# A change to a kernel

A Trainium2 kernel in raw Bass. Each change is traced through the code before it is run; then its result is given, and at the end why.

## The inputs

From the reference program:

~~~python
kernel_name = 'mk_decoder_postln_d2_seqx_r8_3a3897'
~~~

The reference program's inputs, by name, type and shape:

~~~text
x: float32 [32, 128, 128]
ctx_1024: float32 [32, 77, 128]
mask_Bx1x1xS2_if1: int32 [32, 1, 1, 77]
L0_attn_w_q: float32 [16, 64, 128]
L0_attn_w_k: float32 [16, 64, 128]
L0_attn_w_v: float32 [16, 64, 128]
L0_attn_w_o: float32 [128, 1024]
L0_xattn_Wq: float32 [128, 128]
L0_xattn_bq: float32 [128]
L0_xattn_Wk: float32 [128, 128]
L0_xattn_bk: float32 [128]
L0_xattn_Wv: float32 [128, 128]
L0_xattn_bv: float32 [128]
L0_xattn_Wo: float32 [128, 128]
L0_xattn_bo: float32 [128]
L0_xattn_w1: float32 [64, 3]
L0_xattn_b1: float32 [64]
L0_xattn_w2: float32 [64, 64]
L0_xattn_b2: float32 [64]
L0_xattn_w3: float32 [1, 64]
L0_xattn_b3: float32 [1]
L0_ffn_router_w: float32 [8, 128]
L0_ffn_expert_weights: float32 [8, 128, 128]
L1_attn_in_proj_w: float32 [512, 128]
L1_attn_conv_w: float32 [256, 1, 4]
L1_attn_conv_b: float32 [256]
L1_attn_x_proj_w: float32 [96, 256]
L1_attn_dt_proj_w: float32 [256, 64]
L1_attn_dt_proj_b: float32 [256]
L1_attn_A_log: float32 [256, 16]
L1_attn_D: float32 [256]
L1_attn_out_proj_w: float32 [128, 256]
L1_xattn_Wv: float32 [8, 8]
L1_xattn_Wk: float32 [8, 8]
L1_xattn_Wq: float32 [8, 8]
L1_xattn_Wo: float32 [128, 128]
L1_xattn_bo: float32 [128]
L1_ffn_gate_w: float32 [8, 128]
L1_ffn_w1: float32 [8, 128, 128]
L1_ffn_b1: float32 [8, 128]
L1_ffn_w2: float32 [8, 128, 128]
L1_ffn_b2: float32 [8, 128]
L1_ffn_w3: float32 [8, 128, 128]
L1_ffn_b3: float32 [8, 128]
L1_ffn_sw1: float32 [256, 128]
L1_ffn_sw2: float32 [256, 128]
L1_ffn_sw3: float32 [128, 256]
~~~

## The kernel

This version passes the check below. Parts that the changes do not touch are left out, as marked.

~~~python
from contextlib import ExitStack
import concourse.bass as bass
from concourse import mybir
F32 = mybir.dt.float32
BF16 = mybir.dt.bfloat16
I32 = mybir.dt.int32
ALU = mybir.AluOpType
ACT = mybir.ActivationFunctionType
X = mybir.AxisListType.X
P = 128
B = 32
G = 4
NG = B // G
W = G * P
# ... lines 15 to 19 left out
DI, NS, DR, KC = 256, 16, 64, 4
# ... lines 21 to 25 left out
def ones_credit(engine, pairs):
    for semaphore, count in pairs:
        engine.sem_inc(semaphore, count)
# ... lines 29 to 62 left out
def tail_act(c, act, n, bank):
# ... lines 64 to 67 left out
    act.activation(c.yTs[:, :], bank[:, :], ACT.Copy).then_inc(c.yT_copied, 1)
# ... lines 69 to 86 left out
def all_stored(c, sp):
    sp.wait_ge(c.y_stored, (c.n0 + NG) * 16 + 16)
    if not c.last:
        sp.wait_ge(c.yT_stored, (c.n0 + NG) * 16 + 16)
# ... lines 91 to 122 left out
def causal_attention(c, nc, stage):
    n0 = c.n0
    CH = 6
    S = 2 * G
    VARIANCE, RSTD, NORM, TAIL = 1, 2, 2, 4
    sem, bank = c.sem, c.bank
# ... lines 129 to 161 left out
    with nc.Block() as block:
# ... lines 163 to 277 left out
        def _(act):
# ... lines 279 to 299 left out
            def copy_probsT(g, s, half):
# ... lines 301 to 303 left out
                act.activation(probsT[:, half, :, :], probsT_bank[:, :].rearrange("p (m t) -> p m t", m=4),
                               ACT.Copy).then_inc(probsT_copied, 1)
            def copy_outT(g, s):
                act.wait_ge(pv_done, g * S + (s + 1 + 3))
                act.wait_ge(outT_used, g * S + (s + 1))
                act.activation(heads_outT[:, s % 2, :, :], outT_bank[:, :].rearrange("p (m t) -> p m t", m=4),
                               ACT.Copy).then_inc(outT_copied, 1)
# ... lines 311 to 371 left out
def cross_attention(c, nc, stage):
# ... lines 373 to 378 left out
    EXP, TURN, VALUES = (6, 8, 2) if tempered else (1, 3, 1)
    LAST = 10 if tempered else 9
    FRONT = ["k", "q", "v"] if tempered else ["k", "v"]
    SIDE = [["k", "mlp0"], ["mlp1", "mlp2", "mlp3"], ["q", "v"], []] if tempered else [[], ["k"], ["v"], []]
    BIASED, RESIDUAL, NORM, TAIL = ((2, 3), (3, 1), (3, 2), (3, 3)) if tempered else ((1, 2), (2, 0), (2, 1), (2, 3))
    sem, bank = c.sem, c.bank
# ... lines 385 to 397 left out
    ring_bank = [bank(4), bank(5)]
    pv_bank = bank(6)
    ring_done, ring_free = sem(pre + "ring_done"), sem(pre + "ring_free")
# ... lines 401 to 444 left out
    class Body:
# ... lines 446 to 448 left out
        def number(self, name):
            return self.base + self.order.index(name)
# ... lines 451 to 476 left out
    with nc.Block() as block:
        @block.sync
        def _(sp):
# ... lines 480 to 488 left out
            def load_ctx(g):
                if g > 0:
                    sp.wait_ge(ring_free, number_of_v(g - 1) + 3)
# ... lines 492 to 503 left out
            if tempered:
# ... lines 505 to 507 left out
                for g in range(NG):
# ... lines 509 to 511 left out
                    if g + 5 < NG:
# ... lines 513 to 515 left out
            else:
# ... lines 517 to 520 left out
                for g in range(NG):
                    if g + 1 < NG:
# ... lines 523 to 525 left out
                    if g + 3 < NG:
                        load_x(g + 3)
                    if g + 4 < NG:
# ... lines 529 to 531 left out
        def _(pool):
            def spread_keys(i, slot, j):
                pool.wait_ge(scores_done, i + 2)
                pool.tensor_tensor(keys[:, j, :, :], k_sb[:, slot, j, :].unsqueeze(1).broadcast_to([P, HC, SC]),
# ... lines 536 to 543 left out
            def scale(at, j):
                i, slot, own = at.at(j, EXP), (at.k + (j - EXP) // G) % 2, (j - EXP) % G
                pool.wait_ge(pv_done, i + 5)
                pool.tensor_tensor(probs[:, own, :, :], raw[:, slot * G + own, :, :],
                                   inv_t[:, own, :].unsqueeze(2).broadcast_to([P, XH, SC]),
                                   ALU.mult).then_inc(scaled, 1)
            def normalise(i, j):
                pool.wait_ge(sum_inverted, i + 1)
                inverse = row_inv[:, j, :].unsqueeze(2).broadcast_to([P, XH, SC])
                pool.tensor_tensor(probs[:, j, :, :], probs[:, j, :, :], inverse, ALU.mult).then_inc(normed, 1)
            def statistics(g, slot):
# ... lines 555 to 557 left out
                pool.tensor_tensor(qk_heads[:, :, :], qk_sum[:, :].unsqueeze(2).broadcast_to([P, G, XH]),
                                   c.w["head_of"][:, :].unsqueeze(1).broadcast_to([P, G, XH]), ALU.mult)
                pool.drain()
                pool.tensor_tensor(square[:, :, :], square[:, :, :], inv1[:, :, :], ALU.mult).then_inc(feats_ready, 1)
            def add_bias(n):
                pool.wait_ge(c.xs_loaded, (n + 1) * 16)
                pool.tensor_tensor(c.xs[:, :, :], c.xs[:, :, :], w["bo"][:, :].unsqueeze(1).broadcast_to([P, G, P]),
                                   ALU.add).then_inc(xs_biased, 1)
            def first():
                pool.wait_ge(ring_free, FRONT.index("k") + 3)
                for j in range(2):
                    spread_keys(j, 0, j)
            def body(at):
                for j in range(G):
# ... lines 572 to 575 left out
                    if tempered and j == 0 and 1 <= at.k <= NG:
                        statistics(at.g - 1, (at.k - 1) % 2)
                    if there(at.k, j, -2):
                        if j == 2:
                            pool.wait_ge(ring_free, at.number("k") + 3)
                        spread_keys(at.at(j, -2), (at.k + (j + 2) // G) % 2, (j + 2) % G)
                    if there(at.k, j, VALUES):
                        if j == VALUES:
                            pool.wait_ge(ring_free, at.number_before("v") + 3)
                        spread_values(at.at(j, VALUES), (at.k + (j - VALUES) // G) % 2, (j - VALUES) % G)
                    if (n := at.tail(j, BIASED)) is not None:
# ... lines 587 to 589 left out
                    if (n := at.tail(j, RESIDUAL)) is not None:
                        tail_pool(c, pool, n)
            ones_credit(pool, [(keys_done, 5), (v_spread_done, 5)])
# ... lines 593 to 598 left out
        def _(pe):
            def entry(number):
                pe.wait_ge(ring_free, number + 1)
            def scores(at, j):
                i = at.at(j)
                if j == 0:
                    if tempered:
                        pe.wait_ge(ring_free, at.number_before("q") + 3)
# ... lines 607 to 612 left out
                if not tempered:
                    bias = key_bias[:, bass.ds(i, 1), :].broadcast_to([P, HC, SC])
# ... lines 615 to 621 left out
            def project(g, name, number, slot):
                entry(number)
                out = ring_bank[slot]
                if name == "q":
                    pe.wait_ge(c.xTs_loaded, (g + n0 + 1) * 16)
                    last = pe.matmul(out[:, :], w["wq"][:, :], c.xTs[:, :], start=True, stop=True)
                    last.then_inc(ring_done, 1)
                elif name == "v":
# ... lines 630 to 634 left out
                    last.then_inc(ring_done, 1)
                else:
                    pe.wait_ge(c.ctx_loaded, (g + c.ctx0 + 1) * 16)
                    pe.matmul(out[:, 0:G * SC], w["wk"][:, :] if tempered else w_qk[:, :], c.ctxTs[:, :],
                              start=True, stop=True).then_inc(ring_done, 1)
            def temperature_layer(at, layer):
                number = at.number(f"mlp{layer}")
                entry(number)
                out = ring_bank[at.slot(f"mlp{layer}")]
# ... lines 644 to 650 left out
                else:
                    pe.wait_ge(ring_free, at.number(f"mlp{layer - 1}") + 3)
                    rows, weight, source = ((64, w["w1"], feats), (P, w["w2"], hidden1), (P, w["w3"], hidden2))[layer - 1]
                    last = pe.matmul(out[0:rows, 0:G * XH], weight[:, :], source[:, :], start=True, stop=True)
                last.then_inc(ring_done, 1)
            def turn(at, j, k):
# ... lines 657 to 659 left out
                entry(at.number(f"turn{j}_{k}"))
                out = ring_bank[at.slot(f"turn{j}_{k}")]
# ... lines 662 to 664 left out
                last.then_inc(ring_done, 1)
            def times_v(at, j):
                i, slot = at.at(j, TURN + 1), (at.k * G + j - TURN - 1) % (2 * G)
                pe.wait_ge(v_spread_done, i + 6)
                pe.wait_ge(ring_free, (at.number(f"turn{j - 1}_3") if j else at.number_before(f"turn{G - 1}_3")) + 3)
# ... lines 670 to 685 left out
            def first():
                for i, name in enumerate(FRONT):
                    project(0, name, i, i % 2)
            def body(at):
                def side(name):
                    if name.startswith("mlp"):
                        temperature_layer(at, int(name[3:]))
                    else:
                        project(at.g + 1, name, at.number(name), at.slot(name))
                for j in range(G):
                    turns, values = there(at.k, j, TURN), there(at.k, j, TURN + 1)
# ... lines 697 to 701 left out
                    if values:
# ... lines 703 to 711 left out
                    if values:
                        project_out(at, j)
                    if (n := at.tail(j, TAIL)) is not None and not c.last:
                        pe.wait_ge(outT_copied, at.at(j, TURN + 1) + 2 if values else B + 1)
                        if not values:
# ... lines 717 to 725 left out
        def _(act):
# ... lines 727 to 741 left out
            def take(g, p, name, number, slot):
                src = ring_bank[slot]
                act.wait_ge(ring_done, number + 1)
# ... lines 745 to 748 left out
                elif name == "v":
                    act.wait_ge(v_spread_done, g * G + 1)
                    last = act.activation(v_sb[0:SC, p, :], src[0:SC, :], ACT.Copy)
# ... lines 752 to 757 left out
                last.then_inc(ring_free, 1)
            def temperature_layer(at, layer):
                src = ring_bank[at.slot(f"mlp{layer}")]
                act.wait_ge(ring_done, at.number(f"mlp{layer}") + 1)
                out, rows, func, bias = ((feats, 3, ACT.Identity, w["feat_bias"]), (hidden1, 64, ACT.Gelu, w["b1"]),
                                         (hidden2, 64, ACT.Gelu, w["b2"]), (log_t, P, ACT.Identity, w["b3"]))[layer]
                act.activation(out[:, :], src[0:rows, 0:G * XH], func, bias=bias[:, 0:1]).then_inc(ring_free, 1)
# ... lines 765 to 769 left out
            def copy_turn(at, j, k):
                i = at.at(j, TURN)
                act.wait_ge(ring_done, at.number(f"turn{j}_{k}") + 1)
                act.wait_ge(pv_done, i + 7)
                src = ring_bank[at.slot(f"turn{j}_{k}")][0:SC, :].rearrange("p (m t) -> p m t", m=HC)
                act.activation(probsT[0:SC, (j - TURN) % 2, k * HC:(k + 1) * HC, :], src, ACT.Copy).then_inc(ring_free, 1)
            def copy_outT(at, j):
# ... lines 777 to 779 left out
                act.activation(heads_outT[:, (j - TURN - 1) % 2, :], pv_bank[:, 0:P], ACT.Copy).then_inc(outT_copied, 1)
            def first():
                for i, name in enumerate(FRONT):
                    take(0, 0, name, i, i % 2)
            def body(at):
                def side(name):
                    if name.startswith("mlp"):
                        temperature_layer(at, int(name[3:]))
                    else:
                        take(at.g + 1, (at.k + 1) % 2, name, at.number(name), at.slot(name))
                for j in range(G):
                    turns, values = there(at.k, j, TURN), there(at.k, j, TURN + 1)
# ... lines 792 to 796 left out
                    if values:
# ... lines 798 to 808 left out
                    if tempered and j == 1 and 1 <= at.k <= NG:
                        inverse_temperature(at.g - 1)
                    if (n := at.tail(j, TAIL)) is not None:
                        tail_act(c, act, n, pv_bank)
            ones_credit(act, [(ring_free, 2), (outT_copied, 1)])
            if tempered:
                ones_credit(act, [(inv_t_ready, 1)])
            act.wait_ge(zeros_set, 1)
            if not tempered:
                act.wait_ge(w_qk_done, 1)
                act.activation(w_qk[:, :], pv_bank[:, 0:P], ACT.Copy).then_inc(w_qk_copied, 1)
            run(act.Fori, first, body)
        @block.vector
        def _(dve):
            def shift(at, j):
# ... lines 824 to 827 left out
                elif there(at.k, j, G):
                    turned = at.number(f"turn{j - 1}_3") if j else at.number_before(f"turn{G - 1}_3")
                    dve.wait_ge(ring_done, turned + 1)
# ... lines 831 to 836 left out
                dve.tensor_tensor(out.rearrange("p (q m) t -> p q m t", q=NC), score_banks,
                                  largest.unsqueeze(3).broadcast_to([P, NC, HC, SC]), ALU.subtract)\
# ... lines 839 to 843 left out
            def averages(at):
                dve.wait_ge(ring_free, at.number_before("q") + 3)
# ... lines 846 to 852 left out
            def clip(at):
                dve.wait_ge(ring_free, at.number("mlp3") + 3)
# ... lines 855 to 877 left out
            def body(at):
                for j in range(G):
                    if (n := at.tail(j, RESIDUAL)) is not None:
# ... lines 881 to 893 left out
                    if tempered and j == 1 and 1 <= at.k <= NG:
                        clip(at)
                    if (n := at.tail(j, RESIDUAL)) is not None:
                        variance(n)
                    if (n := at.tail(j, NORM)) is not None:
                        tail_dve_norm(c, dve, n)
            ones_credit(dve, [(scores_done, 5), (shift_done, 1), (pv_done, 8), (out_done, 2)])
            if tempered:
                ones_credit(dve, [(sums_done, 2), (scaled, 8), (averaged, 2), (feats_ready, 1)])
# ... lines 903 to 908 left out
def route(c, nc, pre, weight, wT, finish):
    memory = ExitStack()
    sb = stage_memory(nc, memory)
    sem = lambda name: c.sem(pre + name)
# ... lines 913 to 917 left out
    parts = sb(pre + "parts", [P, B, P], BF16)
    logits_done, shift_done, exp_done = sem("logits_done"), sem("shift_done"), sem("exp_done")
    zeros_set, split, turned, copied = sem("zeros_set"), sem("split"), sem("turned"), sem("copied")
    logits = c.bank(0)[:, 0:B * E].rearrange("p (b e) -> p b e", b=B)
    with nc.Block() as block:
        @block.gpsimd
        def _(pool):
            pool.memset(parts[:], 0.0).then_inc(zeros_set, 1)
        @block.tensor
        def _(pe):
            for b in range(B):
                last = pe.matmul(c.bank(0)[:, b * E:(b + 1) * E], c.xT_all[:, b * P:(b + 1) * P], weight[:, :],
# ... lines 930 to 932 left out
            for g in range(NG):
                if g >= 2:
                    pe.wait_ge(copied, g - 1)
                for j in range(G):
                    last = pe.matmul(c.bank(1 + g % 2)[:, j * P:(j + 1) * P], parts[:, g * G + j, :],
# ... lines 938 to 940 left out
        def _(act):
            act.wait_ge(shift_done, 1)
            act.activation(probs[:, :, :], shifted[:, :, :], ACT.Exp).then_inc(exp_done, 1)
            for g in range(NG):
                act.wait_ge(turned, g + 1)
                act.activation(wT[:, g * W:(g + 1) * W], c.bank(1 + g % 2)[:, :], ACT.Copy).then_inc(copied, 1)
        @block.vector
        def _(dve):
# ... lines 949 to 951 left out
            dve.tensor_tensor(shifted[:, :, :], logits, best[:, :].unsqueeze(2).broadcast_to(wide),
# ... lines 953 to 958 left out
            dve.tensor_tensor(probs[:, :, :], probs[:, :, :], inverse[:, :].unsqueeze(2).broadcast_to(wide), ALU.mult)
            dve.drain()
            other = probs[:, :, :].unsqueeze(2).broadcast_to(square)
            own = probs[:, :, :].unsqueeze(3).broadcast_to(square)
# ... lines 963 to 965 left out
            dve.tensor_tensor(equal[:], equal[:], c.w["earlier"][:, :, :].unsqueeze(1).broadcast_to(square), ALU.mult)
# ... lines 967 to 976 left out
            high, mid, low = (parts[:, :, i * 32:i * 32 + E] for i in range(3))
# ... lines 978 to 986 left out
def broadcast_weight(c, pe, out, wT, g, e):
    return pe.matmul(out[:, :], c.part_rows[:, e:e + 1].broadcast_to([P, P]), wT[:, bass.ds(g * W, W)],
                     start=True, stop=True)
def linear_experts(c, nc, stage):
    n0 = c.n0
    sem, bank = c.sem, c.bank
    memory = ExitStack()
    sb = stage_memory(nc, memory)
    R = 4
    wT = sb("e_wT", [P, B * P], BF16)
    bias = sb("e_bias", [P, B])
    scaled = sb("e_scaled", [P, R, W])
    w_done, scaled_done, used = sem("e_w_done"), sem("e_scaled_done"), sem("e_used")
    bias_added = sem("e_bias_added")
    w_bank = [bank(1), bank(2)]
    def finish(dve, probs, chosen, w, top_sum, inverse, scratch):
# ... lines 1003 to 1008 left out
        dve.tensor_tensor(w[:, :, :], w[:, :, :], inverse[:, :].unsqueeze(2).broadcast_to([P, B, E]), ALU.mult)
# ... lines 1010 to 1014 left out
    def run(fori, group, after):
        group(0, None)
        with fori(0, NG - 1) as r:
            group(r + 1, r)
        after(NG - 1)
    with nc.Block() as block:
# ... lines 1021 to 1024 left out
        def _(pool):
            def group(g, tail):
                if tail is not None:
# ... lines 1028 to 1030 left out
        def _(pe):
            def group(g, tail):
                for s in range(E + 2):
# ... lines 1034 to 1039 left out
                    if s >= 2:
                        e = s - 2
                        pe.wait_ge(scaled_done, g * E + (e + 3))
                        for j in range(G):
                            last = pe.matmul(c.y_bank[:, j * P:(j + 1) * P], scaled[:, e % R, j * P:(j + 1) * P],
# ... lines 1045 to 1049 left out
                    if s == 7 and tail is not None:
                        turn(tail)
            def turn(g):
                if not c.last:
                    pe.wait_ge(c.yT_copied, g + n0 + 1)
                tail_pe(c, pe, g + n0, bank(3))
            run(pe.Fori, group, turn)
        @block.scalar
        def _(act):
            def group(g, tail):
                if tail is not None:
                    tail_act(c, act, tail + n0, bank(3))
            run(act.Fori, group, lambda g: tail_act(c, act, g + n0, bank(3)))
        @block.vector
        def _(dve):
            def scale(g, e):
# ... lines 1066 to 1069 left out
                dve.tensor_tensor(scaled[:, e % R, :], w_bank[e % 2][:, :], c.xTs[:, :], ALU.mult)\
                    .then_inc(scaled_done, 1)
            def add_bias(g):
                dve.wait_ge(c.xs_loaded, (g + n0 + 1) * 16)
                dve.tensor_tensor(c.xs[:, :, :], c.xs[:, :, :],
                                  bias[:, bass.ds(g * G, G)].unsqueeze(2).broadcast_to([P, G, P]), ALU.add)\
                    .then_inc(bias_added, 1)
            def variance(g):
                dve.wait_ge(used, g * E + (E + R))
                dve.wait_ge(bias_added, g + 1)
                tail_dve_variance(c, dve, g + n0)
            def group(g, tail):
                scale(g, 0)
                if tail is not None:
                    add_bias(tail)
                scale(g, 1)
                if tail is not None:
                    variance(tail)
                for e in range(2, E):
                    scale(g, e)
                    if e == 4 and tail is not None:
# ... lines 1091 to 1095 left out
            ones_credit(dve, [(scaled_done, 2), (used, R)])
            run(dve.Fori, group, after)
    memory.close()
def gated_experts(c, nc, stage):
    n0 = c.n0
    sem, bank = c.sem, c.bank
# ... lines 1102 to 1113 left out
    h_done, gate_done, hidden_done = sem("f_h_done"), sem("f_gate_done"), sem("f_hidden_done")
    gate_copied, masked, out_done = sem("f_gate_copied"), sem("f_masked"), sem("f_out_done")
    product_done, shared_summed, added, y_done = sem("f_product_done"), sem("f_shared_summed"), sem("f_added"), sem("f_y_done")
    out_bank = bank(5)
    w_bank, h_bank, gate_bank = [bank(1), bank(2)], [bank(3), bank(6)], [bank(4), bank(0)]
# ... lines 1119 to 1122 left out
    def run(fori, group, after):
        group(0, None)
        with fori(0, NG - 1) as r:
            group(r + 1, r)
        after(NG - 1)
    with nc.Block() as block:
# ... lines 1129 to 1132 left out
        def _(pool):
            def add(g, e):
                pool.wait_ge(product_done, g * NI + (NSH + e + 3))
                if e == 0:
                    pool.wait_ge(y_done, g + 1)
                    former = no_sum[:, :]
                else:
                    pool.wait_ge(added, g * E + (e + 2))
                    former = expert_sum[:, (e - 1) % 2, :]
                pool.tensor_tensor(expert_sum[:, e % 2, :], former, product[:, (NSH + e) % 2, :], ALU.add)\
                    .then_inc(added, 1)
            def group(g, tail):
                for e in range(E):
                    add(g, e)
                    if e == 0 and tail is not None:
# ... lines 1148 to 1152 left out
        def _(pe):
# ... lines 1154 to 1157 left out
            def inner(g, s):
# ... lines 1159 to 1168 left out
                pe.matmul(gate_bank[s % 2][:, :], w_gate, rhs, start=True, stop=True).then_inc(gate_done, 1)
# ... lines 1170 to 1191 left out
            def group(g, tail):
                pe.wait_ge(c.xTs_loaded, (g + n0 + 1) * 16)
                for s in range(NI + 1):
                    if s < NI:
                        inner(g, s)
                    if s == 0 and tail is not None:
# ... lines 1198 to 1208 left out
        def _(act):
            def group(g, tail):
                for s in range(NI):
# ... lines 1212 to 1217 left out
                    if s >= NSH:
                        act.wait_ge(gate_done, n + 3)
                        act.activation(gate[:, s % 2, :], gate_bank[s % 2][:, :], ACT.Identity,
                                       bias=c.w["f_b3"][:, s - NSH:s - NSH + 1]).then_inc(gate_copied, 1)
            ones_credit(act, [(hidden_done, 2)])
# ... lines 1223 to 1225 left out
        def _(dve):
            def scale(g, s):
                e = s - NSH
                dve.wait_ge(w_done, g * E + (e + 1))
                dve.wait_ge(gate_done, g * NI + (s + 1))
# ... lines 1231 to 1237 left out
            def multiply(g, s):
                n = g * NI + s
                if s < NSH:
                    dve.wait_ge(hidden_done, n + 3)
                    dve.wait_ge(gate_done, n + 3)
# ... lines 1243 to 1258 left out
            def group(g, tail):
                for s in range(NI + 1):
# ... lines 1261 to 1264 left out
                    if s == 1 and tail is not None:
# ... lines 1266 to 1268 left out
                    if s == 4 and tail is not None:
# ... lines 1270 to 1273 left out
            ones_credit(dve, [(gate_done, 2), (masked, 2), (product_done, 2), (added, 2), (y_done, 1)])
            run(dve.Fori, group, after)
    memory.close()
def mamba(c, nc, stage):
    n0 = c.n0
    sem, bank = c.sem, c.bank
    memory = ExitStack()
    sb = stage_memory(nc, memory)
    TD = DI // P
    U = NS * TD
# ... lines 1284 to 1291 stand in the diff
    dt_in = sb("m_dt_in", [P, W])
    bc, rest, rest2 = sb("m_bc", [3 * BC, W]), sb("m_rest", [3 * BC, W]), sb("m_rest2", [3 * BC, W])
    high, mid = sb("m_high", [3 * BC, W], BF16), sb("m_mid", [3 * BC, W], BF16)
    parts = sb("m_parts", [P, W], BF16)
# ... lines 1296 to 1298 left out
    delta, du = sb("m_delta", [P, TD, W]), sb("m_du", [P, TD, W])
    minus_a, diagonal = sb("m_minus_a", [P, TD, NS]), sb("m_diagonal", [P, TD, P])
    decay, state = sb("m_decay", [P, RD, W]), sb("m_state", [P, R, W])
    c_wide = sb("m_c_wide", [P, RC, W])
    read = sb("m_read", [P, RR, W])
    y = sb("m_y", [P, TD, W])
    zeros_set, a_exp, setup_done = sem("m_zeros_set"), sem("m_a_exp"), sem("m_setup_done")
    ring_done, ring_free = sem("m_ring_done"), sem("m_ring_free")
    conv_done, gate_done, u_done = sem("m_conv_done"), sem("m_gate_done"), sem("m_u_done")
    rest_done, mid_done, rest2_done, parts_ready = sem("m_rest_done"), sem("m_mid_done"), sem("m_rest2_done"), sem("m_parts_ready")
# ... lines 1309 to 1324 stand in the diff
        with fori(0, NG - 2) as r:
            group(r + 1, r + 2, r)
        group(NG - 1, None, NG - 2)
        tail(NG - 1)
    with nc.Block() as block:
# ... lines 1330 to 1333 left out
        def _(pool):
            def add_linear(h):
                pool.wait_ge(lost_done, h + 1)
                pool.tensor_tensor(positive[:, :, :], positive[:, :, :], lost[:, :, :], ALU.subtract)\
                    .then_inc(linear_done, 1)
            def group(g, h, tail):
# ... lines 1340 to 1346 stand in the diff
                        tail_pool(c, pool, tail + n0)
                    if m == 28 and h is not None:
                        add_linear(h)
            for buffer in (padded, decay, dt_in, parts):
                last = pool.memset(buffer[:], 0.0)
            last.then_inc(zeros_set, 1)
            run(pool.Fori, add_linear, group, lambda g: tail_pool(c, pool, g + n0))
# ... lines 1354 to 1361 stand in the diff
                        last.then_inc(c.xTs_used, 1)
                last.then_inc(ring_done, 1)
            def front_step(h, n):
                if n == 0:
                    pe.wait_ge(c.xTs_loaded, (h + n0 + 1) * 16)
# ... lines 1367 to 1393 stand in the diff
                pe.matmul(sum_bank[t][:, :], c.w["ident"][:, :], read[:, m % RR, :],
                          start=False, stop=(n == NS - 1)).then_inc(summed, 1)
            def project_out(g):
                pe.wait_ge(y_ready, g * TD + 4)
# ... lines 1398 to 1405 left out
            def front(h):
                for n in range(NS):
                    front_step(h, n)
            def group(g, h, tail):
                pe.wait_ge(parts_ready, g + 1)
# ... lines 1411 to 1418 stand in the diff
                    pe.matmul(sum_bank[t][:, :], diagonal[:, t, :], u[:, t, :], start=True, stop=False)
                for n in range(NS):
                    if n + 2 < NS:
                        broadcast_c(g, n + 2)
# ... lines 1423 to 1429 stand in the diff
                    if n == 5 and tail is not None:
                        tail_pe(c, pe, tail + n0, c.y_bank)
                    if n == 0 and tail is not None:
                        project_out(tail)
                for t in range(TD):
                    sum_state(g, U - TD + t)
# ... lines 1436 to 1438 left out
            pe.wait_ge(zeros_set, 1)
            pe.wait_ge(setup_done, 1)
            run(pe.Fori, front, group, tail)
# ... lines 1442 to 1449 stand in the diff
                        src = taken(h, f"in{t}")
                        act.activation(conv[:, t, :], src[:, :], ACT.Identity, scale=c.w["m_conv"][:, t, KC - 1:KC],
                                       bias=c.w["m_conv_bias"][:, t:t + 1])
                        act.activation(padded[:, t, :, KC - 1:], by_sequence(src[:, :]), ACT.Copy).then_inc(ring_free, 1)
                if n == 8:
                    for t in range(TD):
                        act.wait_ge(conv_done, h * TD + (t + 1))
                        act.activation(u[:, t, :], conv[:, t, :], ACT.Silu).then_inc(u_done, 1)
                    act.preload_act_table_set(LOG_EXP)
                    for t in range(TD):
                        act.wait_ge(gate_done, h + 1)
                        act.activation(z[:, t, :], taken(h, f"z{t}")[:, :], ACT.Copy).then_inc(ring_free, 1)
                if n == 11:
                    act.activation(dt_in[0:DR, :], taken(h, "dt")[0:DR, :], ACT.Copy).then_inc(ring_free, 1)
                    src = taken(h, "bc")
                    act.activation(high[:, :], src[0:3 * BC, :], ACT.Copy)
                    act.activation(bc[:, :], src[0:3 * BC, :], ACT.Copy).then_inc(ring_free, 1)
                if n == 13:
                    for t in range(TD):
                        src = taken(h, f"delta{t}")
                        bias = c.w["m_dt_bias"][:, t:t + 1]
                        act.activation(exp_v[:, t, :], src[:, :], ACT.Abs, bias=bias).then_inc(abs_done, 1)
                        act.activation(positive[:, t, :], src[:, :], ACT.Relu, bias=bias).then_inc(ring_free, 1)
                    act.wait_ge(abs_done, h * TD + TD)
                    act.activation(exp_v[:, :, :], exp_v[:, :, :], ACT.Exp, scale=-1.0).then_inc(exp_v_done, 1)
                if n == 13:
                    act.wait_ge(rest_done, h + 1)
                    act.activation(mid[:, :], rest[:, :], ACT.Copy).then_inc(mid_done, 1)
                if n == 14:
                    act.wait_ge(lost_done, h + 1)
                    act.activation(log_part[:, :, :], one_plus[:, :, :], ACT.Ln).then_inc(log_done, 1)
                if n == 15:
                    act.wait_ge(rest2_done, h + 1)
                    act.wait_ge(b_done, h * U + 1)
                    for rows, part in ((slice(0, BC), high), (slice(BC, 2 * BC), mid), (slice(2 * BC, 3 * BC), rest2)):
                        last = act.activation(parts[rows, :], part[rows, :], ACT.Copy)
                    last.then_inc(parts_ready, 1)
            def front(h):
# ... lines 1488 to 1496 stand in the diff
                    if n >= 1:
                        copy_c(g, n - 1)
                    for t in range(TD):
                        m = n * TD + t
                        act.wait_ge(scanned, g * U + (m + 1))
                        act.activation(by_sequence(decay[:, m % RD, :])[:, :, 1:], by_sequence(delta[:, t, :])[:, :, 1:], ACT.Exp,
                                       scale=minus_a[:, t, n:n + 1]).then_inc(decay_done, 1)
                    if n == 9 and tail is not None:
                        tail_act(c, act, tail + n0, c.y_bank)
                    if n == 6:
                        act.wait_ge(summed, g * U + RR + 1)
                        act.wait_ge(y_ready, g * TD + 2)
# ... lines 1509 to 1528 stand in the diff
                weight = c.w["m_conv"][:, t, first:first + 1]
                last = dve.scalar_tensor_tensor(out, src, weight, out, ALU.mult, ALU.add)
                if k == KC - 1:
                    last.then_inc(conv_done, 1)
            def front_step(h, m):
                if 6 <= m < 4 + KC * TD:
                    tap(h, (m - 4) // TD, m % TD)
# ... lines 1536 to 1542 stand in the diff
                    dve.tensor_scalar(one_plus[:, :, :], exp_v[:, :, :], 1.0, None, ALU.add).then_inc(one_plus_done, 1)
                if m == 26:
                    dve.wait_ge(mid_done, h + 1)
                    dve.tensor_tensor(rest2[:, :], rest[:, :], mid[:, :], ALU.subtract).then_inc(rest2_done, 1)
                if m == 26:
                    dve.wait_ge(one_plus_done, h + 1)
                    dve.scalar_tensor_tensor(lost[:, :, :], one_plus[:, :, :], -1.0, exp_v[:, :, :],
                                             ALU.add, ALU.subtract).then_inc(lost_done, 1)
            def make_delta(h):
                dve.wait_ge(linear_done, h + 1)
                dve.wait_ge(log_done, h + 1)
                dve.wait_ge(decay_done, h * U + 1)
                dve.tensor_tensor(delta[:, :, :], positive[:, :, :], log_part[:, :, :], ALU.add).then_inc(delta_done, 1)
            def make_du(h):
                dve.wait_ge(delta_done, h + 1)
                dve.tensor_tensor(du[:, :, :], delta[:, :, :], u[:, :, :], ALU.mult)
# ... lines 1559 to 1571 stand in the diff
                    dve.wait_ge(summed, g * U + (U - TD + t + 1 + RR))
                    if t == 0:
                        dve.wait_ge(gate_done, g + 2)
                        dve.wait_ge(out_done, g + 1)
# ... lines 1576 to 1583 left out
                    tail_dve_norm(c, dve, g + n0)
            def front(h):
                for m in range(U):
                    front_step(h, m)
# ... lines 1588 to 1595 stand in the diff
                    if h is not None:
                        front_step(h, m)
                    if tail is not None:
                        tail_step(tail, m)
                if h is not None:
                    make_du(h)
            def tail(g):
                for m in range(U):
# ... lines 1604 to 1610 left out
            ones_credit(dve, [(drive_done, 4), (scanned, RD), (read_done, 2 * R), (summed, RR), (y_ready, 2), (out_done, 1),
                              (decay_done, 1), (b_done, 1)])
            run(dve.Fori, front, group, tail)
    memory.close()
KEPT = ["ident", "part_rows", "minus_half"]
EARLY = ["causal", "a_wq", "a_wk", "a_wv", "a_wo"]
WEIGHTS = {
    "ident": ([P, P], F32), "part_rows": ([P, 2 * NS], F32), "causal": ([P, P], F32), "minus_half": ([P, G], F32),
# ... lines 1619 to 1622 left out
    "m_x_proj": ([P, 2, DR + 6 * NS], F32), "m_dt": ([P, DI], F32), "m_dt_bias": ([P, 2], F32),
    "m_a_log": ([P, 2, NS], F32), "m_d": ([P, 2], F32), "m_out": ([P, 2, P], F32),
# ... lines 1625 to 1637 left out
def decoder(nc, dram, out, stages=(0, 1, 2, 3, 4, 5)):
# ... lines 1639 to 1643 left out
    c.sem = nc.alloc_semaphore
    c.sb = lambda name, shape, dtype=F32: nc.alloc_sbuf_tensor(name, shape, dtype)
    psum = nc.alloc_psum_tensor("psum", [P, 8, 512], F32)
    c.psum = psum
    c.bank = lambda i: psum[:, i, :]
    c.y_bank = c.bank(7)
# ... lines 1650 to 1652 left out
    c.part_rows = c.sb("part_rows16", [P, 2 * NS], BF16)
# ... lines 1654 to 1676 left out
    with nc.Block() as block:
        @block.sync
        def _(sp):
            ones_credit(sp, [(c.resid_done, 1), (c.y_stored, 16), (c.yT_stored, 16), (c.y_transposed, 1),
# ... lines 1681 to 1691 left out
        def _(dve):
            dve.wait_ge(c.early_loaded, 16 * len(KEPT + EARLY))
            dve.tensor_copy(c.ident16[:, :], c.w["ident"][:, :])
            dve.tensor_copy(c.part_rows[:, :], c.w["part_rows"][:, :])
            dve.tensor_copy(c.causal16[:, :].rearrange("p (m t) -> p m t", m=G),
                            c.w["causal"][:, :].unsqueeze(1).broadcast_to([P, G, P]))
    for stage in stages:
        c.last = stage == stages[-1]
        c.n0 = stages.index(stage) * NG
        c.ctx0 = sum(x in (1, 4) for x in stages[:stages.index(stage)]) * NG
# ... lines 1702 to 1721 left out
def layouts(a):
# ... lines 1723 to 1725 left out
    d = {
# ... lines 1727 to 1735 left out
        "earlier": np.broadcast_to(np.arange(E)[None, :] < np.arange(E)[:, None], (P, E, E)).astype(f32),
# ... lines 1737 to 1740 left out
        "part_rows": ((token[:, None] % (2 * NS) == np.arange(2 * NS)[None, :]) & (token[:, None] < 6 * NS)).astype(f32),
# ... lines 1742 to 1752 left out
        "mask": np.broadcast_to(a["mask_Bx1x1xS2_if1"].reshape(1, B * SC), (P, B * SC)),
# ... lines 1754 to 1756 left out
        "x0_bv": np.broadcast_to(a["L0_xattn_bv"][None, :], (SC, P)), "x0_bo": np.broadcast_to(a["L0_xattn_bo"][None, :], (P, P)),
# ... lines 1758 to 1761 left out
        "x0_w3": np.broadcast_to(a["L0_xattn_w3"].T, (64, P)),
        "x0_b3": np.broadcast_to(a["L0_xattn_b3"][None, :], (P, 1)),
        "x1_wq": block_diagonal(a["L1_xattn_Wq"]), "x1_wk": block_diagonal(a["L1_xattn_Wk"]),
        "x1_wv": block_diagonal(a["L1_xattn_Wv"].T), "x1_wo": a["L1_xattn_Wo"].T,
        "x1_bo": np.broadcast_to(a["L1_xattn_bo"][None, :], (P, P)),
# ... lines 1767 to 1780 left out
~~~

## The check

Each version is built for the chip and then run in the instruction-level simulator with its race detector on. The run must end, and the outputs must be finite and agree with the reference within bounds. A version can fail by a data race, a semaphore race, a deadlock, NaN or inf, wrong values, a read of memory that it has not written, or a refusal by the build. The simulator fills memory that was never written with NaN and refuses most reads of bytes that still belong to an earlier tile.

## Change 1, to the kernel above

~~~diff
--- before.py
+++ after.py
@@ -1284,8 +1284,10 @@
     R, RD, RR, RC = 4, 8, 8, 4
     BC = 2 * NS
     LOG_EXP = "natural_log_exp_and_others"
-    ENTRIES = ["in0", "in1", "z0", "z1", "dt", "bc", "delta0", "delta1"]
-    NE = len(ENTRIES)
+    FRONT = {0: ["in0", "in1"], 5: ["z0", "z1"], 8: ["dt", "bc"], 10: ["delta0", "delta1"]}
+    FIRST = sum(FRONT.values(), [])
+    LAST_RING = [f"c{n}" for n in range(NS)]
+    RING = ["c0", "c1"] + sum(([f"c{n + 2}"] * (n + 2 < NS) + FRONT.get(n, []) for n in range(NS)), [])
     padded = sb("m_padded", [P, TD, G, P + KC - 1])
     conv, u = sb("m_conv", [P, TD, W]), sb("m_u", [P, TD, W])
     z, gate = sb("m_z", [P, TD, W]), sb("m_gate", [P, TD, W])
@@ -1309,16 +1311,24 @@
     abs_done, exp_v_done, one_plus_done = sem("m_abs_done"), sem("m_exp_v_done"), sem("m_one_plus_done")
     log_done, lost_done, linear_done = sem("m_log_done"), sem("m_lost_done"), sem("m_linear_done")
     delta_done = sem("m_delta_done")
-    b_done, c_done, c_copied = sem("m_b_done"), sem("m_c_done"), sem("m_c_copied")
+    b_done = sem("m_b_done")
     decay_done, drive_done, scanned = sem("m_decay_done"), sem("m_drive_done"), sem("m_scanned")
     read_done, summed, y_ready = sem("m_read_done"), sem("m_summed"), sem("m_y_ready")
     out_done = sem("m_out_done")
-    drive_bank, c_bank = [bank(0), bank(1)], bank(2)
+    drive_bank = [bank(0), bank(1), bank(2)]
     ring_bank, sum_bank = [bank(3), bank(6)], [bank(4), bank(5)]
     def by_sequence(columns):
         return columns.rearrange("p (j t) -> p j t", j=G)
-    def number(h, name):
-        return h * NE + ENTRIES.index(name)
+    def front_number(h, name):
+        return FIRST.index(name) if isinstance(h, int) and h == 0 else c_number(h - 1, name)
+    def order_of(g):
+        return LAST_RING if isinstance(g, int) and g == NG - 1 else RING
+    def c_number(g, name):
+        return g * len(RING) + (len(FIRST) + order_of(g).index(name))
+    def ring_slot(name, order):
+        return ring_bank[order.index(name) % 2]
+    def front_slot(h, name):
+        return ring_slot(name, FIRST if isinstance(h, int) and h == 0 else RING)
     def run(fori, front, group, tail):
         front(0)
         group(0, 1, None)
@@ -1340,7 +1350,7 @@
                 for m in range(U):
                     n = m // TD
                     pool.wait_ge(scanned, g * U + (m + 1 + RD))
-                    pool.wait_ge(c_copied, g * NS + (n + 2))
+                    pool.wait_ge(ring_free, c_number(g, f"c{n}") + 3)
                     pool.wait_ge(summed, g * U + (m + 1))
                     pool.tensor_tensor(read[:, m % RR, :], state[:, m % R, :], c_wide[:, n % RC, :], ALU.mult).then_inc(read_done, 1)
                     if m == 5 and tail is not None:
@@ -1354,8 +1364,8 @@
         @block.tensor
         def _(pe):
             def entry(h, name, products):
-                pe.wait_ge(ring_free, number(h, name) + 1)
-                out = ring_bank[ENTRIES.index(name) % 2]
+                pe.wait_ge(ring_free, front_number(h, name) + 1)
+                out = front_slot(h, name)
                 for i, (rows, weights, operand) in enumerate(products):
                     last = pe.matmul(out[0:rows, :], weights, operand, start=(i == 0), stop=(i == len(products) - 1))
                     if name == "dt" and i == 0:
@@ -1367,27 +1377,28 @@
                     for t in range(TD):
                         entry(h, f"in{t}", [(P, c.w["m_in"][:, t * P:(t + 1) * P], c.xTs[:, :])])
                 for t in range(TD):
-                    if n == 4 + t:
+                    if n == 5:
                         entry(h, f"z{t}", [(P, c.w["m_in"][:, (TD + t) * P:(TD + t + 1) * P], c.xTs[:, :])])
-                if n == 7:
+                if n == 8:
                     pe.wait_ge(u_done, h * TD + TD)
                     entry(h, "dt", [(DR, c.w["m_x_proj"][:, t, 0:DR], u[:, t, :]) for t in range(TD)])
                 if n == 8:
                     entry(h, "bc", [(3 * BC, c.w["m_x_proj"][:, t, DR:DR + 3 * BC], u[:, t, :]) for t in range(TD)])
-                if n == 9:
-                    pe.wait_ge(ring_free, number(h, "dt") + 3)
+                if n == 10:
+                    pe.wait_ge(ring_free, front_number(h, "dt") + 3)
                 for t in range(TD):
-                    if n == 9 + t:
+                    if n == 10:
                         entry(h, f"delta{t}", [(P, c.w["m_dt"][:, t * P:(t + 1) * P], dt_in[:, :])])
             def broadcast_b(g, m):
                 n = m // TD
-                pe.wait_ge(scanned, g * U + (m - 1 + RD))
-                pe.matmul(drive_bank[m % 2][:, :], c.part_rows[:, n:n + 1].broadcast_to([P, P]), parts[:, :],
+                former = m - 3 if m >= 3 else max(x for x in range(U) if x % 3 == m) - U
+                pe.wait_ge(scanned, g * U + (former + 1 + RD))
+                pe.matmul(drive_bank[m % 3][:, :], c.part_rows[:, n:n + 1].broadcast_to([P, P]), parts[:, :],
                           start=True, stop=True).then_inc(b_done, 1)
             def broadcast_c(g, n):
-                pe.wait_ge(c_copied, g * NS + (n + 1))
-                pe.matmul(c_bank[:, :], c.part_rows[:, NS + n:NS + n + 1].broadcast_to([P, P]), parts[:, :],
-                          start=True, stop=True).then_inc(c_done, 1)
+                pe.wait_ge(ring_free, c_number(g, f"c{n}") + 1)
+                pe.matmul(ring_slot(f"c{n}", order_of(g))[:, :], c.part_rows[:, NS + n:NS + n + 1].broadcast_to([P, P]), parts[:, :],
+                          start=True, stop=True).then_inc(ring_done, 1)
             def sum_state(g, m):
                 n, t = m // TD, m % TD
                 pe.wait_ge(read_done, g * U + (m + 1 + 2 * R))
@@ -1411,8 +1422,6 @@
                 broadcast_b(g, 0)
                 broadcast_c(g, 0)
                 broadcast_b(g, 1)
-                if h is not None:
-                    front_step(h, 0)
                 broadcast_c(g, 1)
                 pe.wait_ge(y_ready, g * TD + 2)
                 for t in range(TD):
@@ -1423,7 +1432,7 @@
                     for t in range(TD):
                         if n + 1 < NS:
                             broadcast_b(g, (n + 1) * TD + t)
-                        if n > 0 and t == 0 and h is not None:
+                        if t == 0 and h is not None:
                             front_step(h, n)
                         if n > 0:
                             sum_state(g, (n - 1) * TD + t)
@@ -1442,8 +1451,8 @@
         @block.scalar
         def _(act):
             def taken(h, name):
-                act.wait_ge(ring_done, number(h, name) + 1)
-                return ring_bank[ENTRIES.index(name) % 2]
+                act.wait_ge(ring_done, front_number(h, name) + 1)
+                return front_slot(h, name)
             def front_step(h, n):
                 if n == 3:
                     for t in range(TD):
@@ -1488,9 +1497,9 @@
                 for n in range(NS):
                     front_step(h, n)
             def copy_c(g, n):
-                act.wait_ge(c_done, g * NS + (n + 1))
+                act.wait_ge(ring_done, c_number(g, f"c{n}") + 1)
                 act.wait_ge(read_done, (g * NS + n) * TD + 2)
-                act.activation(c_wide[:, n % RC, :], c_bank[:, :], ACT.Copy).then_inc(c_copied, 1)
+                act.activation(c_wide[:, n % RC, :], ring_slot(f"c{n}", order_of(g))[:, :], ACT.Copy).then_inc(ring_free, 1)
             def group(g, h, tail):
                 act.wait_ge(delta_done, g + 1)
                 for n in range(NS):
@@ -1509,20 +1518,21 @@
                         act.activation(gate[:, :, :], z[:, :, :], ACT.Silu).then_inc(gate_done, 1)
                         if h is None:
                             act.preload_act_table_set(LOG_EXP)
+                    if n == NS - 1:
+                        copy_c(g, n)
                     if h is not None:
                         front_step(h, n)
-                copy_c(g, NS - 1)
             act.preload_act_table_set(LOG_EXP)
             act.activation(minus_a[:, :, :], c.w["m_a_log"][:, :, :], ACT.Exp).then_inc(a_exp, 1)
             act.wait_ge(zeros_set, 1)
             act.wait_ge(setup_done, 1)
-            ones_credit(act, [(ring_free, 2), (c_copied, 1), (gate_done, 1)])
+            ones_credit(act, [(ring_free, 2), (gate_done, 1)])
             run(act.Fori, front, group, lambda g: tail_act(c, act, g + n0, c.y_bank))
         @block.vector
         def _(dve):
             def tap(h, k, t):
                 if k == 1:
-                    dve.wait_ge(ring_free, number(h, f"in{t}") + 3)
+                    dve.wait_ge(ring_free, front_number(h, f"in{t}") + 3)
                 first = KC - 1 - k
                 src = padded[:, t, :, first:first + P]
                 out = by_sequence(conv[:, t, :])
@@ -1536,7 +1546,7 @@
                     if m % TD == TD - 1:
                         dve.drain()
                 if m == 22:
-                    dve.wait_ge(ring_free, number(h, "bc") + 3)
+                    dve.wait_ge(ring_free, front_number(h, "bc") + 3)
                     dve.tensor_tensor(rest[:, :], bc[:, :], high[:, :], ALU.subtract).then_inc(rest_done, 1)
                 if m == 25:
                     dve.wait_ge(exp_v_done, h + 1)
@@ -1559,13 +1569,13 @@
                 dve.drain()
             def drive_unit(g, m):
                 dve.wait_ge(b_done, g * U + (m + 2))
-                dve.tensor_tensor(drive_bank[m % 2][:, :], drive_bank[m % 2][:, :], du[:, m % TD, :],
+                dve.tensor_tensor(drive_bank[m % 3][:, :], drive_bank[m % 3][:, :], du[:, m % TD, :],
                                   ALU.mult).then_inc(drive_done, 1)
             def scan_unit(g, m):
                 dve.wait_ge(decay_done, g * U + (m + 2))
                 dve.wait_ge(drive_done, g * U + (m + 5))
                 dve.wait_ge(read_done, g * U + (m + 1 + R))
-                dve.tensor_tensor_scan(state[:, m % R, :], decay[:, m % RD, :], drive_bank[m % 2][:, :], 0.0,
+                dve.tensor_tensor_scan(state[:, m % R, :], decay[:, m % RD, :], drive_bank[m % 3][:, :], 0.0,
                                        ALU.mult, ALU.add).then_inc(scanned, 1)
             def gated_output(g):
                 for t in range(TD):
@@ -1588,8 +1598,10 @@
                 make_delta(h)
                 make_du(h)
             def group(g, h, tail):
+                drive_unit(g, 0)
                 for m in range(U):
-                    drive_unit(g, m)
+                    if m + 1 < U:
+                        drive_unit(g, m + 1)
                     if m == U - 1 and h is not None:
                         make_delta(h)
                     scan_unit(g, m)
~~~

### Trace

1. Hunks in order.
 - Ring names: `FRONT`, `FIRST`, `RING`, `LAST_RING` replace `ENTRIES`.
 - `c_done` and `c_copied` go. `drive_bank` becomes banks 0, 1, 2, and bank 2 was `c_bank`. New numbering helpers.
 - Pool waits on `ring_free` for `c_wide`.
 - PE `entry` is renumbered; z moves to n=5, dt to n=8, delta to n=10.
 - `broadcast_b` uses m%3 and a new `former`. `broadcast_c` writes the ring banks 3 and 6.
 - PE `front_step(h, 0)` moves into the n loop.
 - ACT `taken` and `copy_c` are renumbered; `copy_c(15)` precedes `front_step(h, 15)`. Credits shrink.
 - DVE `tap` and rest waits are renumbered; drives and scans use m%3; `drive_unit` runs one unit ahead.

2. Does PE issue in `RING` order? The list is c0 0, c1 1, c2 2, in0 3, in1 4, c3 5, c4 6, c5 7, c6 8, c7 9, z0 10, z1 11, c8 12, c9 13, c10 14, dt 15, bc 16, c11 17, c12 18, delta0 19, delta1 20, c13 21, c14 22, c15 23. PE at step n issues `broadcast_c(g, n + 2)`, a b, then `front_step(h, n)`: c2,in0,in1 at 0; c7,z0,z1 at 5; c10,dt,bc at 8; c12,delta0,delta1 at 10. It matches.

3. Does ACT release in that order? `copy_c(g, n - 1)` opens step n and front comes last. Step 3 gives c2,in0,in1; step 8 c7,z0,z1; step 11 c10,dt,bc; step 13 c12,delta0,delta1; step 15 c14,c15. The same order results.

4. Numbers across groups. `c_number` = 24g+8+index. `front(0)` uses 0..7, group 0 uses 8..31, group 1 starts at 32. Both 8 and 24 are even, so index%2 agrees with number parity. The last group 7 has c0..c15 at 176..191, with `LAST_RING` chosen because g is an int 7. `front_number(1, ..)` takes `order_of(0)`, which is `RING`; loop groups are symbolic and take `RING`. Number k waits `ring_free >= k+1`, with credit 2: entries through k-2 are released, the last user of the same slot. Readers of an ACT result wait k+3, so entry k itself is done. Only ACT increments `ring_free` and only PE increments `ring_done`, so no count mixes.

5. Drive banks. For m=0 `former` is 30-32=-2, wait 32g+7 with credit 8: 32g-1 scans, through unit 30, on bank 0. For m=1, former -1: 32g scans, unit 31, bank 1. For m=2, former -3: 32g-2 scans, unit 29, bank 2. For m=15, former 12: 13 scans. In group 0 the values 7, 8, 6 are met by credit 8. PE therefore never touches a bank DVE still drives or scans. The multiply reads one PSUM tensor plus SBUF `du`, as before.

6. DVE order. `scan_unit` waits `drive_done >= 32g+m+5`, credit 4, hence its own drive. `drive_unit(g, 0)` follows the previous `make_du`, which ends in `dve.drain()`. `make_delta` before scan 31 rewrites `delta` only; its `decay_done >= h*U+1` covers all decays. `du` is rewritten after drive 31: `make_du` waits `delta_done >= h + 1`, which `make_delta`, issued behind drive 31, increments.

7. Removed waits. `c_copied` guarded the c bank, now step 4's wait, and `c_wide` for Pool, now `c_number+3`. `copy_c` keeps `read_done >= 2n+2` past 32g, credit 8: units of c(n-4) are read. `parts` is rewritten by ACT at step 15 after `b_done >= h*U+1`; c15 is issued at PE n=13, before b30 and b31. The Trainium skill's TensorE page says matmuls start and complete in program order, so the c reads are covered.

8. Deadlock at the group start? in0 needs c1 released (ACT step 2), in1 needs c2 (ACT step 3, after decays 0..5, which need no scan of this group). c3 needs in0, released at the end of ACT step 3, after decay 7, which needs 0 scans. b3 and b4 follow. No cycle.

9. At PE n=5: b12 is issued, then z0 needs c6 (ACT step 7, decay 13, 6 scans). z1 needs c7 at the head of ACT step 8 (decay 15, 8 scans). DVE with b12 reaches scan 11 and tap m=11, so `conv_done` arrives. ACT then does z0, freeing c8. The gate at ACT step 6 needs one sum, issued at n=1. Closed by b12 preceding `front_step`.

10. At n=8: dt needs c9 (ACT step 10, decay 19, 12 scans) and `u_done` from ACT step 8; bc needs c10 (decay 21, 14 scans). b18 gives 18 scans. c11 needs dt, released after decay 23: 16 scans. Reads 12..14 need few sums; 14 are issued. Fine.

11. At n=10: delta1 needs c12 (decay 25, 18 scans; b22 gives 22). ACT step 13 then waits `rest_done`, from DVE m=22, now behind drive 23. b23 follows delta1, which needs only the head of ACT step 13. No cycle. c13 needs delta0, released before that wait. c15 needs c13 at ACT step 14; `lost_done` comes at m=26 behind drive 27, and b27 is at n=12. b31 needs scan 28, whose decay is ACT step 14.

12. `front(0)`: z0 (2) needs in0; dt (4) needs z0, released at ACT step 8; delta0 (6) needs dt. PE, ACT and `FIRST` agree.

13. The look-ahead against tails. PE issues b0 and b1, then waits `y_ready >= g*TD+2` before b2. DVE gated output of the former group must therefore come by `tail_step` m=0, since m=1 now sits behind drive 2; formerly m=1 also worked. Its m is in left-out lines. Likewise `tail_pe` at n=5 follows b13, so DVE reaches tail step 12 and no longer 13. That line is also unseen. Neither is shown to fail; both stay as risk.

14. Weighing: the ring order, slots, parity, `former` values and the printed wait cycles all close. The riskiest new access is the c broadcast into banks 3 and 6, closed by `pe.wait_ge(ring_free, c_number(g, f"c{n}") + 1)`. The remaining danger is a deadlock through the unseen placement in step 13. A pass is the forecast.

Verdict before the run: it passes the check (chance of passing: 77 in 100).

### Result

The version passed the check. It also gave the right result on a Trainium2 chip.

## Why change 1 passed

A near version failed with a data race:

~~~text
PsumBankConflict: PSUM bank conflict (core 0): Activation READ(psum) and the earlier PE WRITE(psum) both use PSUM bank 3, partitions 0-31, and nothing orders them: the earlier instruction is PE instruction #4267 and engine Activation is only synchronized with PE instructions through #4266.
Prior Instruction I-7589 :  PE Matmult wait:S[m_ring_free]>=3 out=[dt.float32@psum_set+1536:[[4096, 128], [1, 512]]] in=[dt.float32@xTs_set:[[512, 128], [1, 512]], dt.float32@w_m_in_set+256:[[512, 128], [1, 128]]] start_tensor_calc=True stop_tensor_calc=True tile_size=(128, 128) tile_position=(0, 0)  update:S[m_ring_done]++1
[cut]
~~~

From that version to this one (the hunks that bear on the fault; 3 others are left out):

~~~diff
--- before.py
+++ after.py
@@ -1321,8 +1322,12 @@
     def front_number(h, name):
         return FIRST.index(name) if isinstance(h, int) and h == 0 else c_number(h - 1, name)
+    def order_of(g):
+        return LAST_RING if isinstance(g, int) and g == NG - 1 else RING
     def c_number(g, name):
-        return g * len(RING) + (len(FIRST) + RING.index(name))
-    def ring_slot(name):
-        return ring_bank[RING.index(name) % 2]
+        return g * len(RING) + (len(FIRST) + order_of(g).index(name))
+    def ring_slot(name, order):
+        return ring_bank[order.index(name) % 2]
+    def front_slot(h, name):
+        return ring_slot(name, FIRST if isinstance(h, int) and h == 0 else RING)
     def run(fori, front, group, tail):
         front(0)
@@ -1361,5 +1366,5 @@
             def entry(h, name, products):
                 pe.wait_ge(ring_free, front_number(h, name) + 1)
-                out = ring_slot(name)
+                out = front_slot(h, name)
                 for i, (rows, weights, operand) in enumerate(products):
                     last = pe.matmul(out[0:rows, :], weights, operand, start=(i == 0), stop=(i == len(products) - 1))
@@ -1448,5 +1453,5 @@
             def taken(h, name):
                 act.wait_ge(ring_done, front_number(h, name) + 1)
-                return ring_slot(name)
+                return front_slot(h, name)
             def front_step(h, n):
                 if n == 3:
~~~

The easiest thing to break was the pairing of ring number and bank in `front(0)`. `front_number` takes `FIRST.index(name)` there, so the slot must alternate in that same order. The line that keeps it is `return ring_slot(name, FIRST if isinstance(h, int) and h == 0 else RING)`.

The near version used `ring_bank[RING.index(name) % 2]` everywhere. That put in0 (3) in bank 6, and in1 (4) and z0 (10) both in bank 3. z0 has number 2, so it waits `ring_free >= 3`. With credit 2 this proves only that in0 was released, while in1 was the last user of bank 3.

The message fits. The PE write waits `S[m_ring_free]>=3`, goes to `psum_set+1536` (3 x 512, bank 3) and reads `w_m_in_set+256`, the z0 weights. The Activation read is likely that of in1, since its instruction is not printed. The rule, that nothing may leave two engines on one PSUM bank and quadrant unordered, comes from the message and the Trainium skill's PSUM page.

With `front_slot`, in0 and z0 share bank 3 and in1 and z1 share bank 6, so `ring_free >= k + 1` releases the right user. `order_of` likewise keeps group 7 contiguous. With `RING` numbers its c3 would wait for 176 + 5 + 1 = 182, while credit and releases reach 181 (not run).

The trace in hindsight. Step 4 decided it: FIRST, RING and the last group's order each keep index parity equal to number parity, and entry k waits for release of k-2. Step 12 matched the issue order of `front(0)`. Neither spelled out the in1/z0 collision that a single `RING` slot rule would cause.

Recounted: 24 ring names, group 7 at 176 to 191, `former` -2, -1, -3 giving waits 7, 8, 6, and 18 scans from b18.

Step 13 rested on left-out `tail_step` lines. The pass settles that no deadlock arises from PE's wait for `y_ready` before b2 or from `tail_pe` behind b13.

To carry over. When several uses are merged into one two-bank ring, check for each separately ordered phase (prologue, loop, last group) that the list that gives the wait number also gives the bank, and that index parity equals number parity, so that entry k-2 really was the bank's last user.
